# A change to a kernel

A Trainium2 kernel in raw Bass. Each change is traced through the code before it is run; then its result is given, and at the end why.

## The inputs

From the reference program:

~~~python
kernel_name = 'mk_metaformer_d4_conv_nhwc128_r4_e77193'
~~~

The reference program's inputs, by name, type and shape:

~~~text
x: float32 [2, 32, 32, 32]
L0_conv_in_proj_w: float32 [128, 32]
L0_conv_conv_w: float32 [64, 1, 3, 3]
L0_conv_conv_b: float32 [64]
L0_conv_x_proj_w: float32 [4, 40, 64]
L0_conv_dt_projs_w: float32 [4, 64, 8]
L0_conv_dt_projs_b: float32 [4, 64]
L0_conv_A_logs: float32 [256, 16]
L0_conv_Ds: float32 [256]
L0_conv_ln_w: float32 [64]
L0_conv_ln_b: float32 [64]
L0_conv_out_proj_w: float32 [32, 64]
L0_ffn_W: float32 [32, 32]
L0_ffn_V: float32 [32, 32]
L0_ffn_gamma: float32 [32]
L0_ffn_beta: float32 [32]
L1_conv_W: float32 [3, 3, 32, 32]
L1_conv_beta: float32 [3]
L1_conv_v: float32 [3]
L1_conv_bias: float32 [3]
L1_ffn_gate_w: float32 [16, 32]
L1_ffn_gate_b: float32 [16]
L1_ffn_weight1: float32 [16, 33, 128]
L1_ffn_weight2: float32 [16, 129, 32]
L2_conv_coefs: float32 [32, 32, 15]
L2_conv_bias: float32 [1, 1, 1, 32]
L2_conv_diag_bias: float32 [1, 1, 1, 32]
L2_ffn_W: float32 [32, 32]
L2_ffn_V: float32 [32, 32]
L2_ffn_gamma: float32 [32]
L2_ffn_beta: float32 [32]
L3_conv_Wq: float32 [32, 32]
L3_conv_Wk: float32 [32, 32]
L3_conv_Wv: float32 [32, 32]
L3_conv_pos1: float32 [1, 1, 2, 64, 64]
L3_conv_pos2: float32 [1, 1, 2, 16, 16]
L3_conv_pos3: float32 [1, 1, 2, 256, 256]
L3_conv_pos4: float32 [1, 1, 2, 4, 4]
L3_conv_Wo: float32 [32, 32]
L3_conv_bo: float32 [32]
L3_ffn_gate_w: float32 [16, 32]
L3_ffn_gate_b: float32 [16]
L3_ffn_weight1: float32 [16, 33, 128]
L3_ffn_weight2: float32 [16, 129, 32]
~~~

## The kernel

This version passes the check below. Parts that the changes do not touch are left out, as marked.

~~~python
import itertools
import numpy as np
import concourse.bass as bass
from concourse import mybir
from contextlib import ExitStack
F32 = mybir.dt.float32
BF16 = mybir.dt.bfloat16
I32 = mybir.dt.int32
ACT = mybir.ActivationFunctionType
ALU = mybir.AluOpType
AX_X = mybir.AxisListType.X
NB, SIDE, C = 2, 32, 32
T = SIDE * SIDE
R = NB * C
D = 64
NS = 16
WIN = 8
NW = (SIDE // WIN) ** 2
POS = WIN * WIN
L = NB * POS
RANK = 8
BANK = 512
E, HID, TOPK = 16, 128, 8
MARK = -3e38
NLEV = 5
# ... lines 26 to 43 left out
def build_program(nc, io):
    with ExitStack() as ctx:
        sig = Signals(nc, ctx)
        chain_n = {"dve": 0, "act": 0, "pool": 0}
        def sb(name, shape, dt=F32, stack=ctx):
            return stack.enter_context(nc.sbuf_tensor(name, shape, dt))
        def ps(name, shape, dt=F32, stack=ctx):
            return stack.enter_context(nc.psum_tensor(name, shape, dt))
        def chain(eng, name):
            c = Chain(eng, sig["chain_" + name])
            c.n = chain_n[name]
            return c
        def unchain(c, name):
            chain_n[name] = c.n
        ident = sb("ident", [128, 128])
        ones64 = sb("ones64", [R, R])
        eps6 = sb("eps6", [128, 1])
        eps5 = sb("eps5", [128, 1])
# ... lines 62 to 66 left out
        ln_warm = sb("ln_warm", [128, 1])
        stream = sb("stream", [128, BANK], BF16)
        def keep_streaming(pe, dump, n):
            for _ in range(n):
                pe.matmul(dump, stream[:, 0:128], stream[:], start=True, stop=True)
        ln_uses = [0]
        class Norm:
# ... lines 74 to 84 left out
            def turn(self, pe, h, j):
                t = (4 * h + j) * 128
                ins = pe.transpose(self.turned[h][:, j * R:(j + 1) * R], x[:, t:t + 128], ident[0:R, 0:R])
                if j == 3:
                    ins.then_inc(sig["ln_turned"], 1)
            def turn_back(self, pe, h, j):
                if j == 0:
                    pe.wait_ge(*self.at("ln_scaled", h))
                ins = pe.transpose(self.back[h][:, j * 128:(j + 1) * 128], xn_tok[:, 4 * h + j], ident[:])
# ... lines 94 to 102 left out
            def dve(self, dve):
                by_token = lambda t: t.rearrange("p (g c) -> p g c", c=C)
                spread = lambda t: t.rearrange("p (g a) -> p g a", a=1).broadcast_to([128, 4 * NB, C])
                tok = lambda h: xn_tok[:, 4 * h:4 * h + 4].rearrange("p j r -> p (j r)")
# ... lines 107 to 138 left out
        with ExitStack() as st:
            x_tok = sb("x_tok", [128, T // 128, NB, C], stack=st)
            p_x = ps("p_x", [R, T], stack=st)
            with nc.Block() as block:
                @block.sync
                def _(sp):
                    sp.dma_start(ident[:], io["ident"]).then_inc(sig["load_const"], 16)
                    for b in range(NB):
                        sp.dma_start(x_tok[:, :, b, :], io["x"][b].rearrange("(j p) c -> p j c", p=128)).then_inc(sig["load_x"], 16)
                    sp.wait_ge(sig["load_const"], 16)
                @block.gpsimd
                def _(pool):
                    pool.memset(eps6[:], 1e-6)
                    pool.memset(eps5[:], 1e-5)
                    pool.memset(ones64[:], 1.0)
                    pool.memset(stream[:], 1.0)
                @block.tensor
                def _(pe):
                    pe.wait_ge(sig["load_x"], 32)
                    pe.wait_ge(sig["load_const"], 16)
                    for j in range(T // 128):
                        last = pe.transpose(p_x[:, j * 128:(j + 1) * 128], x_tok[:, j].rearrange("p b c -> p (b c)"), ident[:])
                    last.then_inc(sig["x_turned"], 1)
                @block.vector
                def _(dve):
                    dve.wait_ge(sig["x_turned"], 1)
                    dve.tensor_copy(x[:], p_x[:])
        with ExitStack() as st:
            z_gate = sb("z_gate", [128, T], stack=st)
            seq = sb("seq", [128, 2, NW, L], stack=st)
            conv = sb("conv", [128, NW, POS], stack=st)
# ... lines 170 to 176 stand in the diff
            b_parts = sb("b_parts", [96, 2, NW * L], BF16, stack=st)
# ... lines 178 to 184 stand in the diff
                b_conv = sb("b_conv", [128, 1], stack=s2)
                w_bc = sb("w_bc", [128, 2, D], stack=s2)
                xw = sb("xw", [RANK, 4, D], stack=s2)
                dtw = sb("dtw", [RANK, 4, D], stack=s2)
                b_dt = sb("b_dt", [128, 2], stack=s2)
                w_dt = sb("w_dt", [128, 2, 128], stack=s2)
# ... lines 191 to 198 stand in the diff
                    p_v = ps("p_v", [128, T], stack=s3)
                    p_z = ps("p_z", [128, T], stack=s3)
                    norm = Norm(p_a, p_b, eps6)
                    MID = SIDE // 2
                    tap_rows = lambda k, y0, n: padded[:, k // 3 + y0:k // 3 + y0 + n, k % 3:k % 3 + SIDE]
                    taps = step[:].rearrange("p k n -> p (k n)")[:, 0:9 * 128].rearrange("p (k m) -> p k m", k=9)
                    with nc.Block() as block:
                        @block.sync
                        def _(sp):
                            for t, n in ((w_in, "w_in"), (w_conv, "w_conv"), (b_conv, "b_conv"), (decay, "a_log")):
                                sp.dma_start(t[:], io[n]).then_inc(sig["load_in"], 16)
                            for t, n in ((w_bc, "w_bc"), (xw, "xw"), (dtw, "dtw"), (b_dt, "b_dt"), (perm, "perm"),
                                         (skip, "skip"), (pick_f, "pick"), (w_out, "w_out"),
                                         (ln_w, "ln_w"), (ln_b, "ln_b"), (unperm, "unperm")):
                                sp.dma_start(t[:] if t is not pick_f else t, io[n]).then_inc(sig["load_scan"], 16)
                            sp.wait_ge(sig["load_scan"], 16 * 11)
                        @block.gpsimd
                        def _(pool):
                            pool.memset(padded[:], 0.0).then_inc(sig["border_zero"], 1)
                            pool.memset(w_dt[:], 0.0)
                            pool.wait_ge(sig["load_in"], 64)
                            for k in range(9):
                                last = pool.tensor_scalar(taps[:, k], ident[:], w_conv[:, k:k + 1], None, ALU.mult)
                            last.then_inc(sig["taps"], 1)
# ... lines 223 to 251 left out
                        def _(act):
# ... lines 253 to 255 left out
                            for h in range(2):
                                act.wait_ge(sig["xv"], h + 1)
                                act.activation(padded[:, 1 + 16 * h:17 + 16 * h, 1:1 + SIDE],
                                               p_v[:, h * BANK:(h + 1) * BANK].rearrange("p (y x) -> p y x", y=16),
                                               ACT.Copy).then_inc(sig["padded_in"], 1)
# ... lines 261 to 265 left out
                            def gate(wy, src):
                                dst = conv[:, 4 * wy:4 * wy + 4].rearrange("p w (y x) -> p y w x", y=WIN)
                                act.activation(dst, src.rearrange("p y (w x) -> p y w x", w=4), ACT.Silu, bias=b_conv[:, 0:1])
# ... lines 269 to 277 left out
                with ExitStack() as s3:
                    p_t = ps("p_t", [L, NW * D], stack=s3)
                    p_w = ps("p_w", [128, 128], stack=s3)
                    p_s = ps("p_s", [128, 4, BANK], stack=s3)
                    NPAIR = NW // 2
                    ln_one = sb("ln_one", [128, 2], stack=s2)
                    with nc.Block() as block:
                        @block.gpsimd
# ... lines 286 to 291 stand in the diff
                                for b in range(NB):
                                    rows = slice(b * D, (b + 1) * D)
                                    last = pe.matmul(p_t[b * POS:(b + 1) * POS, w * D:(w + 1) * D], conv[rows, w], ident[rows, rows],
                                                     start=True, stop=True)
                                if w % 8 == 7:
# ... lines 297 to 301 left out
                            for i in range(NPAIR):
                                pe.wait_ge(sig["tok_copied"], i // 4 + 1)
# ... lines 304 to 315 left out
                        def _(dve):
                            for h in range(2):
                                dve.wait_ge(sig["tok_turned"], h + 1)
                                dve.tensor_copy(tok[:, 8 * h:8 * h + 8].rearrange("p w d -> p (w d)"), p_t[:, h * BANK:(h + 1) * BANK]).then_inc(sig["tok_copied"], 1)
                            dve.wait_ge(sig["step_weight"], 1)
                            for back in range(2):
                                rows = slice(back * D, (back + 1) * D)
# ... lines 323 to 328 left out
                        def _(act):
                            for i in range(1, NPAIR, 2):
                                act.wait_ge(sig["seq_made"], i + 1)
                                copy_seq(i, act.copy).then_inc(sig["seq_copied_odd"], 1)
                with ExitStack() as s3:
# ... lines 334 to 344 left out
                    seqf = seq[:].rearrange("p k w l -> p k (w l)")
                    with nc.Block() as block:
# ... lines 347 to 379 left out
                        def _(dve):
                            for i in range(NCH + 1):
# ... lines 382 to 385 left out
                                if 1 <= i <= 4:
                                    own = cols(i - 1)[1]
                                    dve.wait_ge(sig["part_hi"], i)
                                    dve.tensor_tensor(rest[:, own], p_bc[:, i - 1], part[0][:, own], ALU.subtract).then_inc(sig["rest"], 1)
                                if i < NCH:
                                    dve.wait_ge(sig["kept"], i + 1)
                                    dve.tensor_tensor(drive[:, k, c], ex[:, k, c], drive[:, k, c], ALU.subtract).then_inc(sig["lost"], 1)
# ... lines 393 to 400 left out
                                if 1 <= i <= 4:
                                    dve.wait_ge(sig["part_mid"], i)
                                    dve.tensor_tensor(part[2][:, own], rest[:, own], part[1][:, own], ALU.subtract).then_inc(sig["part_lo"], 1)
# ... lines 404 to 408 left out
                            for m in range(4):
                                k, c = wide(m)
                                dve.wait_ge(sig["log1"], 2 * m + 2)
                                dve.scalar_tensor_tensor(step[:, k, c], step[:, k, c], ln_one[:, 0:1], above[:, k, c],
                                                         ALU.subtract, ALU.add).then_inc(sig["softplus"], 1)
# ... lines 414 to 416 left out
                        def _(sp):
                            for i, s in enumerate(("part_hi", "part_mid", "part_lo")):
                                sp.wait_ge(sig[s], 4)
                                for k in range(2):
                                    for dst, row in ((b_parts, 0), (c_parts, 32)):
                                        sp.dma_start(dst[32 * i:32 * i + 32, k], part[i][k * R + row:k * R + row + 32]).then_inc(sig["parts_stacked"], 16)
# ... lines 423 to 453 stand in the diff
                                if not on_pool(u):
                                    if u >= 2:
                                        pe.wait_ge(sig["scanned"], u - 1)
                                    for h in range(2):
                                        c = slice(c0 + h * BANK, c0 + (h + 1) * BANK)
                                        last = pe.matmul(p_bb[:, u % 2, h * BANK:(h + 1) * BANK], pick[:, n], b_parts[:, k, c], start=True, stop=True)
                                    last.then_inc(sig["b_spread"], 1)
                                if u >= 1:
                                    pe.wait_ge(sig["p_cb_read"], cb_uses(u))
                                for h in range(2):
# ... lines 464 to 479 stand in the diff
                                for h in range(2):
# ... lines 481 to 488 stand in the diff
                            if u >= 2:
                                act.wait_ge(sig["scanned"], u - 1)
                            src = step[:, k, c0:c0 + UC].rearrange("p (w l) -> p w l", l=L)
                            zero = d_a[:, u % 2].rearrange("p (w l) -> p w l", l=L)
                            dst = p_bb[:, u % 2].rearrange("p (w l) -> p w l", l=L) if on_pool(u) else zero
# ... lines 494 to 499 stand in the diff
                            act.activation(cb[:, u % RING], p_cb[:], ACT.Copy).then_inc(sig["p_cb_read"], 1)
                            if u % SHARE == 0:
                                act.wait_ge(sig["p_cb_made"], cb_uses(u) + 2)
# ... lines 503 to 515 stand in the diff
                                dve.wait_ge(sig["b_spread"], spread_before(u) + 1)
                                dve.tensor_tensor(p_bb[:, u % 2], drive[:, k, c0:c0 + UC], p_bb[:, u % 2], ALU.mult).then_inc(sig["d_bu"], 1)
                            dve.wait_ge(sig["d_a"], u + 1)
                            if u >= RING:
                                dve.wait_ge(sig["hc"], u - RING + 1)
                            if on_pool(u):
                                dve.wait_ge(sig["d_a_zero"], u // SHARE + 1)
                                dve.wait_ge(sig["d_bu_pool"], u // SHARE + 1)
                                decays, inputs = p_bb[:, u % 2], d_bu_of(u)
                            else:
# ... lines 526 to 534 stand in the diff
                        for u in range(NU):
                            if u in (2, 2 + NS):
                                c = slice(u // NS * UC, (u // NS + 1) * UC)
                                pool.tensor_tensor(drive[:, 1, c], step[:, 1, c], seqf[:, 1, c], ALU.mult)
                            if u % SHARE == 0:
                                k, c0, n = unit(u + SHARE - 1)
                                pool.wait_ge(sig["p_cb_read"], cb_uses(u) + 2)
                                pool.tensor_tensor(d_bu_of(u), drive[:, k, c0:c0 + UC], d_bu_of(u), ALU.mult).then_inc(sig["d_bu_pool"], 1)
                            pool.wait_ge(sig["scanned"], u + 1)
                            pool.wait_ge(sig["p_cb_read"], cb_uses(u) + 1)
# ... lines 545 to 647 stand in the diff
    keep_streaming, stream = loc["keep_streaming"], loc["stream"]
    x, xn, ident, eps5, eps6, ones64, xn_tok = (loc[k] for k in ("x", "xn", "ident", "eps5", "eps6", "ones64", "xn_tok"))
    ln_sq = loc["ln_sq"]
    def halves():
        return [(h, slice(h * BANK, (h + 1) * BANK)) for h in range(2)]
    def recurrent(tag, swept, use, beside):
# ... lines 654 to 656 left out
        with ExitStack() as st:
# ... lines 658 to 665 left out
            with ExitStack() as s2:
# ... lines 667 to 672 left out
                with nc.Block() as block:
                    @block.sync
                    def _(sp):
                        for t, src in ((w, io[tag + "_W"]), (v, io[tag + "_V"]), (gb, io[tag + "_gb"])):
                            sp.dma_start(t[:], src).then_inc(s("load"), 16)
                        beside.load(sp)
                        sp.wait_ge(*at("load", 48))
                    @block.tensor
                    def _(pe):
# ... lines 682 to 684 left out
                        for h, c in halves():
                            for b in range(NB):
                                rows = slice(b * C, (b + 1) * C)
# ... lines 688 to 718 left out
                    def _(act):
                        norm.act(act)
                        act.wait_ge(*at("stats", 1))
                        act.activation(mv[hi, 4:5], mv[hi, 1:2], ACT.Sqrt, bias=eps5[hi, 0:1]).then_inc(s("sd"), 1)
                        if swept:
                            beside.act_root(act, p_a)
                        act.wait_ge(*at("shift", 1))
                        for h, c in halves():
                            act.activation(by_batch[hi, c, 0], p_w[quarter(0, h), 0], ACT.Identity, bias=mv[hi, 6:7], scale=mv[hi, 5:6])
                    @block.gpsimd
                    def _(pool):
                        pool.memset(yx[0:C, 0:NB * T], 0.0)
            with ExitStack() as s2:
# ... lines 732 to 779 left out
                        def _(act):
                            for t in range(T):
                                act.wait_ge(s("preact"), t + 1)
                                act.activation(yx[0:C, NB * (t + 1):NB * (t + 2)], p_step[:, t % 2], ACT.Sigmoid).then_inc(s("state"), 1)
                        @block.vector
                        def _(dve):
                            dve.wait_ge(s("state"), HALF)
                            front.add_states(dve, 0)
                            front.dve(dve)
                            dve.wait_ge(s("state"), BULK)
                            front.add_states(dve, 1)
                            front.dve_bulk(dve)
                        @block.gpsimd
                        def _(pool):
                            front.pool(pool)
                    front.rest(p_z)
                else:
# ... lines 797 to 799 left out
                    NSEG = T // SEG
# ... lines 801 to 807 left out
                    def flock(i, f, at):
                        total = NSEG - SWEEPS + 1 + i // SEG
                        first, end = (0, NSEG // 2) if f == 0 else (NSEG // 2, total)
# ... lines 811 to 868 left out
                def _(dve):
                    dve.tensor_tensor(x[0:C], x[0:C], by_batch[0:C, 1:T + 1, 0], ALU.add)
                    dve.wait_ge(*at("moved", 1))
                    dve.tensor_tensor(x[C:R], x[C:R], xn[C:R], ALU.add)
                @block.scalar
                def _(act):
                    act.activation(xn[C:R], by_batch[0:C, 1:T + 1, 1], ACT.Copy).then_inc(s("moved"), 1)
# ... lines 876 to 970 left out
            def _(pool):
                pool.memset(pad1[:], 0.0).then_inc(sig["bin_zero"], 1)
# ... lines 973 to 988 left out
            def _(act):
                norm.act(act)
                for n in range(NACT):
                    act.wait_ge(sig["act_in"], n + 1)
                    act.activation(sg[:, n], sg[:, n], ACT.Sign).then_inc(sig["act_sign"], 1)
                act.wait_ge(sig["acts"], 1)
                act.copy(further, inner).then_inc(sig["acts_further"], 1)
# ... lines 996 to 1018 left out
    def experts(tag, use):
# ... lines 1020 to 1022 left out
        G = NB * E
        NTG = T // 128
        with ExitStack() as st:
            gate = sb(tag + "gate", [R, G], stack=st)
# ... lines 1027 to 1053 left out
                def _(sp):
                    for t, n in ((gate, tag + "_gate"), (gate_b, tag + "_gate_b"), (w1, tag + "_w1"), (w2, tag + "_w2"), (b2, tag + "_b2"), (own, "own")):
                        sp.dma_start(t[:], io[n]).then_inc(s("load"), 16)
                    sp.dma_start(pooled[3 * C:], io["own_one"]).then_inc(s("load"), 16)
                    sp.wait_ge(*at("load", 112))
                @block.gpsimd
                def _(pool):
                    pool.memset(pooled[0:3 * C], 0.0).then_inc(s("zeros"), 1)
# ... lines 1062 to 1154 left out
            def _(sp):
                sp.dma_start(ew[:], io["eq_w"]).then_inc(sig["load_eq"], 16)
                sp.dma_start(eb[:], io["eq_b"]).then_inc(sig["load_eq"], 16)
                sp.wait_ge(sig["load_eq"], 32)
# ... lines 1159 to 1186 left out
            def _(act):
                norm.act(act)
# ... lines 1189 to 1216 left out
    with ExitStack() as st:
        NTG = T // 128
        HEADS = 2
        HC = C // 4 // HEADS
# ... lines 1221 to 1233 left out
        centre = sb("centre", [R, 2, 128], stack=st)
# ... lines 1235 to 1247 left out
        NU, FIRST, EARLY = len(units), 6, 7
# ... lines 1249 to 1293 left out
        def score(pe, dst, u, j, n=0):
# ... lines 1295 to 1328 left out
        class Front:
# ... lines 1330 to 1626 left out
            def rest(self, p_z):
# ... lines 1628 to 1632 left out
                RUNS = ((2, 0, 0, 8), (0, 0, 8, 12), (0, 1, 12, 16), (2, 1, 16, 24))
# ... lines 1634 to 1645 left out
                with nc.Block() as block:
# ... lines 1647 to 1782 left out
                    def _(dve):
# ... lines 1784 to 1828 left out
                        def divide(i):
# ... lines 1830 to 1832 left out
                            src = ring(f"o{i}").rearrange("p (t j c) -> p t j c", t=4, c=32)
# ... lines 1834 to 1866 left out
                    def _(act):
# ... lines 1868 to 1888 left out
                        def copy_run(i):
                            g, half, _, _ = RUNS[i]
# ... lines 1891 to 1894 left out
                            src = ring(f"b{i}")[0:32].rearrange("p (u v y x) -> p u v y x", v=SIDE // side, y=side, x=side)
                            dst = og[:, i % 2].rearrange("p (u y v x) -> p u v y x", v=SIDE // side, y=side, x=side)
# ... lines 1897 to 1966 left out
    with ExitStack() as st:
        o_tok = sb("o_tok", [128, T // 128, NB, C], stack=st)
        p_o = ps("fp_o", [128, T // 128 * R], stack=st)
        with nc.Block() as block:
            @block.tensor
            def _(pe):
                for j in range(T // 128):
                    last = pe.transpose(p_o[:, j * R:(j + 1) * R], x[:, j * 128:(j + 1) * 128], ident[0:R, 0:R])
                last.then_inc(sig["out_turned"], 1)
            @block.vector
            def _(dve):
                dve.wait_ge(sig["out_turned"], 1)
                dve.tensor_copy(o_tok[:].rearrange("p j b c -> p (j b c)"), p_o[:]).then_inc(sig["out_tok"], 1)
            @block.sync
            def _(sp):
                sp.wait_ge(sig["out_tok"], 1)
                for b in range(NB):
                    sp.dma_start(io["out"][b].rearrange("(j p) c -> p j c", p=128), o_tok[:, :, b, :]).then_inc(sig["stored"], 16)
                sp.wait_ge(sig["stored"], 32)
def scan_orders():
# ... lines 1987 to 1999 left out
    rows = [(b, int(q)) for q in along for b in range(NB)]
    cols = [(b, int(q) % WIN * WIN + int(q) // WIN) for q in along for b in range(NB)]
    return [rows, cols, rows[::-1], cols[::-1]]
def constants():
# ... lines 2004 to 2017 left out
    centre = np.zeros((NB, C, 2, NB, 2, C), np.float32)
# ... lines 2019 to 2040 left out
    return np.concatenate([v, v], axis=0)
# ... lines 2042 to 2047 left out
def pack(i):
# ... lines 2049 to 2057 left out
    for back in range(2):
        for kl in range(2):
            for t in range(2):
                w_bc[back, :, kl, t, back, :] = xp[2 * back + kl, RANK + t * NS:RANK + (t + 1) * NS].T
    a["w_bc"] = w_bc.reshape(2 * D, 2, 4 * NS)
    a["xw"] = xp[:, :RANK].transpose(1, 0, 2)
# ... lines 2064 to 2070 stand in the diff
    for l in ("L0", "L2"):
        a[l + "_W"] = twice(i[l + "_ffn_W"].T)
        v = np.zeros((2 * C, 128), np.float32)
        v[:C, :C] = i[l + "_ffn_V"].T
        v[C:, :C] = np.eye(C, dtype=np.float32)
# ... lines 2076 to 2152 left out
~~~

## The check

Each version is built for the chip and then run in the instruction-level simulator with its race detector on. The run must end, and the outputs must be finite and agree with the reference within bounds. A version can fail by a data race, a semaphore race, a deadlock, NaN or inf, wrong values, a read of memory that it has not written, or a refusal by the build. The simulator fills memory that was never written with NaN and refuses most reads of bytes that still belong to an earlier tile.

## Change 1, to the kernel above

~~~diff
--- before.py
+++ after.py
@@ -170,7 +170,9 @@
             w_out = sb("w_out", [128, R], stack=st)
             ln_w = sb("ln_w", [128, 1], stack=st)
             ln_b = sb("ln_b", [128, 1], stack=st)
-            skip = sb("skip", [128, 2], stack=st)
+            skip = sb("skip", [L, 4, D], stack=st)
+            tok_skip = sb("tok_skip", [L, NW, D], stack=st)
+            y_l = sb("y_l", [L, 4, NW, D], stack=st)
             unperm = sb("unperm", [L, 4, L], stack=st)
             step = sb("step", [128, 2, NW * L], stack=st)
             drive = sb("drive", [128, 2, NW * L], stack=st)
@@ -178,7 +180,8 @@
             c_parts = sb("c_parts", [96, 2, NW * L], BF16, stack=st)
             decay = sb("decay", [128, 2, NS], stack=st)
             pick = sb("pick", [96, NS, 128], BF16, stack=st)
-            y_seq = sb("y_seq", [128, 2, NW * L], stack=st)
+            tok = sb("tok", [L, NW, D], stack=st)
+            zeros = sb("zeros", [128, 128], BF16, stack=st)
             with ExitStack() as s2:
                 w_in = sb("w_in", [R, 2, 128], stack=s2)
                 w_conv = sb("w_conv", [128, 9], stack=s2)
@@ -191,8 +194,7 @@
                 perm = sb("perm", [L, 4, L], stack=s2)
                 padded = sb("padded", [128, SIDE + 2, SIDE + 2], stack=s2)
                 acc = sb("acc", [128, SIDE // 2, SIDE], stack=s2)
-                pick_f = y_seq[0:96, 0].rearrange("p (n m) -> p n m", n=NS)
-                tok = sb("tok", [L, NW, D], stack=s2)
+                pick_f = y_l[0:96, 0:2].rearrange("p k w d -> p (k w d)").rearrange("p (n m) -> p n m", n=NS)
                 with ExitStack() as s3:
                     p_a = ps("p_a", [128, T], stack=s3)
                     p_b = ps("p_b", [128, T], stack=s3)
@@ -286,6 +288,13 @@
                         def _(pool):
                             pool.tensor_copy(pick[:], pick_f)
                             pool.memset(ln_one[:], 0.0)
+                            pool.memset(zeros[:], 0.0)
+                            pool.tensor_tensor(skip[:, 0:2], skip[:, 0:2], skip[:, 2:4], ALU.add).then_inc(sig["skip_pairs"], 1)
+                            pool.wait_ge(sig["skip_pairs"], 1)
+                            pool.tensor_tensor(skip[:, 0], skip[:, 0], skip[:, 1], ALU.add).then_inc(sig["skip_pairs"], 1)
+                            pool.wait_ge(sig["skip_pairs"], 2)
+                            pool.wait_ge(sig["tok_copied"], 2)
+                            pool.tensor_tensor(tok_skip[:], tok[:], skip[:, 0:1].broadcast_to([L, NW, D]), ALU.mult)
                         @block.tensor
                         def _(pe):
                             for w in range(NW):
@@ -423,31 +432,62 @@
                             sp.wait_ge(sig["parts_stacked"], 192)
             with ExitStack() as s2:
                 UC = NW * L // 2
+                HW8 = NW // 2
                 RING = 3
                 p_bb = ps("p_bb", [128, 2, UC], stack=s2)
                 p_cb = ps("p_cb", [128, UC], stack=s2)
-                p_y = ps("p_y", [128, UC], stack=s2)
+                p_y = ps("p_y", [L, HW8, 128], stack=s2)
                 d_a = sb("d_a", [128, 2, UC], stack=s2)
                 hs = sb("hs", [128, RING, UC], stack=s2)
                 cb = sb("cb", [128, RING, UC], stack=s2)
                 hc = sb("hc", [128, RING, UC], stack=s2)
                 d_bu = sb("d_bu", [128, 2, UC], stack=s2)
+                y_raw = sb("y_raw", [L, HW8, D], stack=s2)
+                y_tok = sb("y_tok", [L, NW, D], stack=s2)
+                y_sq = sb("y_sq", [L, NW, D], stack=s2)
+                stat = sb("stat", [L, 3, NW], stack=s2)
+                y_img = sb("y_img", [128, SIDE, SIDE], stack=s2)
+                p_img = p_bb[:, 0]
+                p_o = p_bb[:, 1]
+                p_late = p_cb[:, BANK:2 * BANK].rearrange("p (w d) -> p w d", d=D)
                 NU = 4 * NS
                 SHARE = 4
+                VISITS = (53, 55, 58, 61)
+                PER_VISIT = HW8 // len(VISITS)
                 def on_pool(u):
                     return u % SHARE == SHARE - 1
                 def spread_before(u):
                     return u - u // SHARE
                 def cb_uses(u):
-                    return u + (u + SHARE - 1) // SHARE
+                    return u + (u + SHARE - 1) // SHARE + sum(v < u for v in VISITS)
                 def d_bu_of(u):
                     return d_bu[:, u // SHARE % 2]
                 def unit(u):
                     g, n = divmod(u, NS)
                     return g // 2, (g % 2) * UC, n
+                def group_out(g, w, n):
+                    return y_l[:].rearrange("p (b k) w d -> p k w b d", b=2)[:, g // 2, HW8 * (g % 2) + w:HW8 * (g % 2) + w + n]
+                def group_in(w, n):
+                    return p_y[:, w:w + n].rearrange("p w (b d) -> p w b d", b=2)
                 with nc.Block() as block:
                     @block.tensor
                     def _(pe):
+                        def sum_states(v, w, n):
+                            for j in range(w, w + n):
+                                last = pe.matmul(p_y[:, j], hc[:, v % RING, j * L:(j + 1) * L], ident[:],
+                                                 start=False, stop=(v % NS == NS - 1 and j % 4 == 3))
+                            return last
+                        def clear_sums():
+                            for w in (0, 4):
+                                pe.matmul(p_y[:, w:w + 4].rearrange("p w d -> p (w d)"), zeros[:], stream[:], start=True, stop=False)
+                        def in_order(dst, w, n, orders, first, skips, last):
+                            out = dst.rearrange("p w d -> p (w d)")
+                            if skips:
+                                pe.matmul(out, ident[:], tok_skip[:, w:w + n].rearrange("p w d -> p (w d)"), start=first, stop=False)
+                            for i, k in enumerate(orders):
+                                ins = pe.matmul(out, unperm[:, k], y_l[:, k, w:w + n].rearrange("p w d -> p (w d)"),
+                                                start=(first and not skips and i == 0), stop=(last and i == len(orders) - 1))
+                            return ins
                         for u in range(NU + RING):
                             if u < NU:
                                 k, c0, n = unit(u)
@@ -464,16 +504,21 @@
                                     c = slice(c0 + h * BANK, c0 + (h + 1) * BANK)
                                     last = pe.matmul(p_cb[:, h * BANK:(h + 1) * BANK], pick[:, n], c_parts[:, k, c], start=True, stop=True)
                                 last.then_inc(sig["p_cb_made"], 1)
+                            if u == NU + RING - 2:
+                                pe.wait_ge(sig["p_cb_read"], cb_uses(NU))
+                                in_order(p_late, HW8, HW8, (0, 2), True, True, False)
                             if u >= RING:
                                 v = u - RING
-                                n = v % NS
-                                if n == 0 and v:
+                                if v % NS == 0 and v:
                                     pe.wait_ge(sig["y_read"], v // NS)
+                                if v % NS == 0:
+                                    clear_sums()
                                 pe.wait_ge(sig["hc"], v + 1)
-                                for h in range(2):
-                                    c = slice(h * BANK, (h + 1) * BANK)
-                                    last = pe.matmul(p_y[:, c], ident[:], hc[:, v % RING, c], start=(n == 0), stop=(n == NS - 1))
-                                last.then_inc(sig["y_summed"], 1)
+                                if v < NU - 1:
+                                    sum_states(v, 0, HW8).then_inc(sig["y_summed"], 1)
+                                else:
+                                    for w in (0, 4):
+                                        sum_states(v, w, 4).then_inc(sig["y_last"], 1)
                             if u < NU and u % SHARE == 0:
                                 k, c0, n = unit(u + SHARE - 1)
                                 pe.wait_ge(sig["p_cb_read"], cb_uses(u) + 1)
@@ -481,8 +526,33 @@
                                     c = slice(c0 + h * BANK, c0 + (h + 1) * BANK)
                                     last = pe.matmul(p_cb[:, h * BANK:(h + 1) * BANK], pick[:, n], b_parts[:, k, c], start=True, stop=True)
                                 last.then_inc(sig["p_cb_made"], 1)
+                            if u in VISITS:
+                                w = PER_VISIT * VISITS.index(u)
+                                pe.wait_ge(sig["y_read"], 3)
+                                pe.wait_ge(sig["p_cb_read"], cb_uses(u) + 1)
+                                in_order(p_cb[:, 0:PER_VISIT * D].rearrange("p (w d) -> p w d", d=D), w, PER_VISIT, range(4), True, True, True).then_inc(sig["p_cb_made"], 1)
+                        for i, w in enumerate((0, 4)):
+                            pe.wait_ge(sig["y_last_read"], i + 1)
+                            last = in_order(p_late[:, w:w + 4], HW8 + w, 4, (1, 3), False, False, w == 4)
+                        last.then_inc(sig["y_in_order"], 1)
+                        for h in range(2):
+                            pe.wait_ge(sig["y_normed"], h + 1)
+                            for w in range(HW8 * h, HW8 * (h + 1)):
+                                for b in range(NB):
+                                    rows = slice(b * POS, (b + 1) * POS)
+                                    last = pe.matmul(p_img[b * D:(b + 1) * D, w * POS:(w + 1) * POS], y_tok[rows, w], ident[rows, rows], start=True, stop=True)
+                            last.then_inc(sig["y_turned"], 1)
+                            if h == 0:
+                                keep_streaming(pe, p_y[:, 0:4].rearrange("p w d -> p (w d)"), 5)
+                        for h in range(2):
+                            pe.wait_ge(sig["y_gated"], h + 1)
+                            pe.matmul(p_o[0:R, h * BANK:(h + 1) * BANK], w_out[:], y_img[:, 16 * h:16 * h + 16].rearrange("p y x -> p (y x)"),
+                                      start=True, stop=True).then_inc(sig["mixed"], 1)
                     @block.scalar
                     def _(act):
+                        def read_y(g):
+                            act.wait_ge(sig["y_summed"], (g + 1) * NS)
+                            act.copy(group_out(g, 0, HW8), group_in(0, HW8)).then_inc(sig["y_read"], 1)
                         act.wait_ge(sig["first_decay_zero"], 1)
                         for u in range(NU):
                             k, c0, n = unit(u)
@@ -494,6 +564,8 @@
                             if on_pool(u):
                                 act.activation(dst[:, :, 0:1], zero[:, :, 0:1], ACT.Copy).then_inc(sig["d_a_zero"], 1)
                             act.activation(dst[:, :, 1:L], src[:, :, 1:L], ACT.Exp, scale=decay[:, k, n:n + 1]).then_inc(sig["d_a"], 1)
+                            if u >= NS and u % NS == RING:
+                                read_y(u // NS - 1)
                             act.wait_ge(sig["p_cb_made"], cb_uses(u) + 1)
                             if u >= RING:
                                 act.wait_ge(sig["hc"], u - RING + 1)
@@ -503,13 +575,37 @@
                                 if u >= 2 * SHARE:
                                     act.wait_ge(sig["scanned"], u - SHARE)
                                 act.activation(d_bu_of(u), p_cb[:], ACT.Copy).then_inc(sig["p_cb_read"], 1)
+                            if u in VISITS:
+                                w = PER_VISIT * VISITS.index(u)
+                                act.wait_ge(sig["p_cb_made"], cb_uses(u) + 2)
+                                act.activation(y_raw[:, w:w + PER_VISIT].rearrange("p w d -> p (w d)"), p_cb[:, 0:PER_VISIT * D], ACT.Copy).then_inc(sig["p_cb_read"], 1)
+                        act.activation(ln_warm[:], eps5[:], ACT.Sqrt)
+                        def squares(h):
+                            w = slice(HW8 * h, HW8 * (h + 1))
+                            act.wait_ge(sig["y_centred"], h + 1)
+                            act.activation(y_sq[:, w], y_tok[:, w], ACT.Square).then_inc(sig["y_squared"], 1)
+                        def roots(h):
+                            w = slice(HW8 * h, HW8 * (h + 1))
+                            act.wait_ge(sig["y_sqsum"], h + 1)
+                            act.activation(stat[:, 2, w], stat[:, 1, w], ACT.Sqrt, bias=eps5[:, 0:1], scale=1.0 / D).then_inc(sig["y_sd"], 1)
+                        def scale_shift(h):
+                            act.wait_ge(sig["y_turned"], h + 1)
+                            for wy in (2 * h, 2 * h + 1):
+                                src = p_img[:, 4 * wy * POS:(4 * wy + 4) * POS].rearrange("p (w y x) -> p y w x", w=4, y=WIN)
+                                dst = y_img[:, WIN * wy:WIN * wy + WIN].rearrange("p y (w x) -> p y w x", w=4)
+                                act.activation(dst, src, ACT.Identity, bias=ln_b[:, 0:1], scale=ln_w[:, 0:1]).then_inc(sig["y_scaled"], 1)
+                        squares(0)
+                        roots(0)
+                        for i, w in enumerate((0, 4)):
+                            act.wait_ge(sig["y_last"], i + 1)
+                            act.copy(group_out(3, w, 4), group_in(w, 4)).then_inc(sig["y_last_read"], 1)
+                        squares(1)
+                        scale_shift(0)
+                        roots(1)
+                        scale_shift(1)
                     @block.vector
                     def _(dve):
-                        def read_y(g):
-                            k, c0, _ = unit(g * NS)
-                            dve.wait_ge(sig["y_summed"], (g + 1) * NS)
-                            dve.scalar_tensor_tensor(y_seq[:, k, c0:c0 + UC], seqf[:, k, c0:c0 + UC], skip[:, k:k + 1], p_y[:],
-                                                     ALU.mult, ALU.add).then_inc(sig["y_read"], 1)
+                        link = chain(dve, "dve")
                         for u in range(NU):
                             k, c0, n = unit(u)
                             if not on_pool(u):
@@ -526,9 +622,37 @@
                                 dve.wait_ge(sig["d_bu"], spread_before(u) + 1)
                                 decays, inputs = d_a[:, u % 2], p_bb[:, u % 2]
                             dve.tensor_tensor_scan(hs[:, u % RING], decays, inputs, 0.0, ALU.mult, ALU.add).then_inc(sig["scanned"], 1)
-                            if u >= NS and u % NS == 1:
-                                read_y(u // NS - 1)
-                        read_y(3)
+                        half = lambda h: slice(HW8 * h, HW8 * (h + 1))
+                        spread = lambda n, w: stat[:, n, w].rearrange("p (w a) -> p w a", a=1).broadcast_to([L, HW8, D])
+                        def centre(h, src):
+                            w = half(h)
+                            link(dve.tensor_reduce(stat[:, 0, w], src, AX_X, ALU.add))
+                            link(dve.tensor_scalar(stat[:, 0, w], stat[:, 0, w], 1.0 / D, None, ALU.mult))
+                            dve.tensor_tensor(y_tok[:, w], src, spread(0, w), ALU.subtract).then_inc(sig["y_centred"], 1)
+                        def normalise(h):
+                            w = half(h)
+                            dve.wait_ge(sig["y_squared"], h + 1)
+                            dve.tensor_reduce(stat[:, 1, w], y_sq[:, w], AX_X, ALU.add).then_inc(sig["y_sqsum"], 1)
+                            dve.wait_ge(sig["y_sd"], h + 1)
+                            link(dve.reciprocal(stat[:, 2, w], stat[:, 2, w]))
+                            dve.tensor_tensor(y_tok[:, w], y_tok[:, w], spread(2, w), ALU.mult).then_inc(sig["y_normed"], 1)
+                        def gate(h):
+                            dve.wait_ge(sig["y_scaled"], 2 * h + 2)
+                            v = y_img[:, 16 * h:16 * h + 16]
+                            dve.tensor_tensor(v, v, z_gate[:, h * BANK:(h + 1) * BANK].rearrange("p (y x) -> p y x", y=16), ALU.mult).then_inc(sig["y_gated"], 1)
+                        dve.wait_ge(sig["p_cb_read"], cb_uses(VISITS[-1] + 1))
+                        centre(0, y_raw[:])
+                        normalise(0)
+                        dve.wait_ge(sig["y_in_order"], 1)
+                        centre(1, p_late)
+                        normalise(1)
+                        gate(0)
+                        gate(1)
+                        for h in range(2):
+                            c = slice(h * BANK, (h + 1) * BANK)
+                            dve.wait_ge(sig["mixed"], h + 1)
+                            dve.tensor_tensor(x[:, c], x[:, c], p_o[0:R, c], ALU.add)
+                        unchain(link, "dve")
                     @block.gpsimd
                     def _(pool):
                         pool.memset(d_a[:].rearrange("p u (w l) -> p (u w) l", l=L)[:, :, 0:1], 0.0).then_inc(sig["first_decay_zero"], 1)
@@ -545,103 +669,6 @@
                             if u >= RING:
                                 pool.wait_ge(sig["y_summed"], u - RING + 1)
                             pool.tensor_tensor(hc[:, u % RING], hs[:, u % RING], cb[:, u % RING], ALU.mult).then_inc(sig["hc"], 1)
-            with ExitStack() as s2:
-                y_l = sb("y_l", [L, 4, NW, D], stack=s2)
-                y_tok = sb("y_tok", [L, NW, D], stack=s2)
-                y_sq = sb("y_sq", [L, NW, D], stack=s2)
-                stat = sb("stat", [L, 3, NW], stack=s2)
-                y_img = sb("y_img", [128, SIDE, SIDE], stack=s2)
-                p_tr = ps("p_tr", [128, 4, BANK], stack=s2)
-                p_tok = ps("p_tok", [L, NW * D], stack=s2)
-                p_o = ps("p_o", [128, T], stack=s2)
-                yv = y_seq[:].rearrange("p k (w l) -> p k w l", l=L)
-                NTR = 2 * NW // 4
-                p_img = p_tr[:, 0:2].rearrange("p h n -> p (h n)")
-                with nc.Block() as block:
-                    def group(i):
-                        return i % 4 // 2, 8 * (i // 4) + 4 * (i % 2)
-                    @block.tensor
-                    def _(pe):
-                        for i in range(NTR):
-                            k, w0 = group(i)
-                            if i >= 4:
-                                pe.wait_ge(sig["yl_copied_even" if i % 2 == 0 else "yl_copied_odd"], (i - 4) // 2 + 1)
-                            for j in range(4):
-                                last = pe.transpose(p_tr[:, i % 4, j * 128:(j + 1) * 128], yv[:, k, w0 + j], ident[:])
-                            last.then_inc(sig["yl_turned"], 1)
-                        for h in range(2):
-                            pe.wait_ge(sig["yl_copied_even"], NTR // 4 * (h + 1))
-                            pe.wait_ge(sig["yl_copied_odd"], NTR // 4 * (h + 1))
-                            for k in range(4):
-                                last = pe.matmul(p_tok[:, h * BANK:(h + 1) * BANK], unperm[:, k],
-                                                 y_l[:, k, 8 * h:8 * h + 8].rearrange("p w d -> p (w d)"), start=(k == 0), stop=(k == 3))
-                            last.then_inc(sig["y_in_order"], 1)
-                        keep_streaming(pe, p_o[:, 0:BANK], 16)
-                        for w in range(NW):
-                            if w % 8 == 0:
-                                pe.wait_ge(sig["y_normed"], w // 8 + 1)
-                            for b in range(NB):
-                                rows = slice(b * POS, (b + 1) * POS)
-                                last = pe.matmul(p_img[b * D:(b + 1) * D, w * POS:(w + 1) * POS], y_tok[rows, w], ident[rows, rows], start=True, stop=True)
-                            if w % 8 == 7:
-                                last.then_inc(sig["y_turned"], 1)
-                        for h in range(2):
-                            pe.wait_ge(sig["y_gated"], h + 1)
-                            pe.matmul(p_o[0:R, h * BANK:(h + 1) * BANK], w_out[:], y_img[:, 16 * h:16 * h + 16].rearrange("p y x -> p (y x)"),
-                                      start=True, stop=True).then_inc(sig["mixed"], 1)
-                    def copy_yl(i, copy):
-                        k, w = group(i)
-                        return copy(y_l[:].rearrange("p (b k) w d -> p k w b d", b=2)[:, k, w:w + 4],
-                                    p_tr[:, i % 4].rearrange("p (w b d) -> p w b d", w=4, b=2))
-                    @block.vector
-                    def _(dve):
-                        link = chain(dve, "dve")
-                        for i in range(0, NTR, 2):
-                            dve.wait_ge(sig["yl_turned"], i + 1)
-                            copy_yl(i, dve.tensor_copy).then_inc(sig["yl_copied_even"], 1)
-                        in_half = [slice(8 * h, 8 * h + 8) for h in range(2)]
-                        pt = p_tok[:].rearrange("p (w d) -> p w d", d=D)
-                        spread = lambda n, w: stat[:, n, w].rearrange("p (w a) -> p w a", a=1).broadcast_to([L, NW // 2, D])
-                        for h, w in enumerate(in_half):
-                            dve.wait_ge(sig["y_in_order"], h + 1)
-                            link(dve.tensor_reduce(stat[:, 0, w], pt[:, w], AX_X, ALU.add))
-                            link(dve.tensor_scalar(stat[:, 0, w], stat[:, 0, w], 1.0 / D, None, ALU.mult))
-                            dve.tensor_tensor(y_tok[:, w], pt[:, w], spread(0, w), ALU.subtract).then_inc(sig["y_centred"], 1)
-                        for h, w in enumerate(in_half):
-                            dve.wait_ge(sig["y_squared"], h + 1)
-                            dve.tensor_reduce(stat[:, 1, w], y_sq[:, w], AX_X, ALU.add).then_inc(sig["y_sqsum"], 1)
-                        for h, w in enumerate(in_half):
-                            dve.wait_ge(sig["y_sd"], h + 1)
-                            link(dve.reciprocal(stat[:, 2, w], stat[:, 2, w]))
-                            dve.tensor_tensor(y_tok[:, w], y_tok[:, w], spread(2, w), ALU.mult).then_inc(sig["y_normed"], 1)
-                        for h in range(2):
-                            dve.wait_ge(sig["y_scaled"], 2 * h + 2)
-                            v = y_img[:, 16 * h:16 * h + 16]
-                            dve.tensor_tensor(v, v, z_gate[:, h * BANK:(h + 1) * BANK].rearrange("p (y x) -> p y x", y=16), ALU.mult).then_inc(sig["y_gated"], 1)
-                        for h in range(2):
-                            c = slice(h * BANK, (h + 1) * BANK)
-                            dve.wait_ge(sig["mixed"], h + 1)
-                            dve.tensor_tensor(x[:, c], x[:, c], p_o[0:R, c], ALU.add)
-                        unchain(link, "dve")
-                    @block.scalar
-                    def _(act):
-                        for i in range(1, NTR, 2):
-                            act.wait_ge(sig["yl_turned"], i + 1)
-                            copy_yl(i, act.copy).then_inc(sig["yl_copied_odd"], 1)
-                        act.activation(ln_warm[:], eps5[:], ACT.Sqrt)
-                        for h in range(2):
-                            w = slice(8 * h, 8 * h + 8)
-                            act.wait_ge(sig["y_centred"], h + 1)
-                            act.activation(y_sq[:, w], y_tok[:, w], ACT.Square).then_inc(sig["y_squared"], 1)
-                        for h in range(2):
-                            w = slice(8 * h, 8 * h + 8)
-                            act.wait_ge(sig["y_sqsum"], h + 1)
-                            act.activation(stat[:, 2, w], stat[:, 1, w], ACT.Sqrt, bias=eps5[:, 0:1], scale=1.0 / D).then_inc(sig["y_sd"], 1)
-                        for wy in range(SIDE // WIN):
-                            act.wait_ge(sig["y_turned"], wy // 2 + 1)
-                            src = p_img[:, 4 * wy * POS:(4 * wy + 4) * POS].rearrange("p (w y x) -> p y w x", w=4, y=WIN)
-                            dst = y_img[:, WIN * wy:WIN * wy + WIN].rearrange("p y (w x) -> p y w x", w=4)
-                            act.activation(dst, src, ACT.Identity, bias=ln_b[:, 0:1], scale=ln_w[:, 0:1]).then_inc(sig["y_scaled"], 1)
         more(nc, io, locals())
 def more(nc, io, loc):
     ctx, sig, sb, ps, chain, unchain, Norm = (loc[k] for k in ("ctx", "sig", "sb", "ps", "chain", "unchain", "Norm"))
@@ -2064,7 +2091,7 @@
     a["dtw"] = i[p + "dt_projs_w"].transpose(2, 0, 1)
     a["b_dt"] = i[p + "dt_projs_b"].reshape(2, 2, D).transpose(0, 2, 1).reshape(128, 2)
     a["a_log"] = i[p + "A_logs"].reshape(2, 2, D, NS).transpose(0, 2, 1, 3).reshape(128, 2, NS)
-    a["skip"] = i[p + "Ds"].reshape(2, 2, D).transpose(0, 2, 1).reshape(128, 2)
+    a["skip"] = np.broadcast_to(i[p + "Ds"].reshape(1, 4, D), (L, 4, D))
     a["w_out"] = two(i[p + "out_proj_w"].T)
     a["ln_w"] = twice(i[p + "ln_w"].reshape(D, 1))
     a["ln_b"] = twice(i[p + "ln_b"].reshape(D, 1))
~~~

### Trace

1. The diff, hunk by hunk.
 - Buffers: `skip` becomes [L,4,D]. `tok_skip`, `y_l`, `tok` and `zeros` join `st`; `y_seq` goes; `pick_f` views `y_l`.
 - Setup block: Pool fills `zeros`, folds `skip`, and writes `tok_skip`, using a new semaphore `skip_pairs`.
 - Scan block, PE: `p_y` is [L,8,128]. It adds `clear_sums`, `sum_states`, four visits into `p_cb` bank 0, `p_late` in `p_cb` bank 1, and the LN tail.
 - Scan block, ACT: it takes over `read_y`, plus the visit copies and the LN steps, with `y_last` and `y_last_read`.
 - Scan block, DVE: LN tail, gate and residual. The separate last block is removed.
 - `pack`: `skip` is broadcast to (L,4,D).

2. Sizes. NW=16, L=128, UC=1024, HW8=8, NU=64. PSUM holds `p_bb` 8 KiB, `p_cb` 4 KiB and `p_y` 4 KiB: exactly 16 KiB. The printed scan-phase SBUF tensors come to about 104 KiB for `st` and 66 KiB for `s2`, and the visible outer tensors are small, so there is ample room under about 208 KiB. The log phase between has tensors on omitted lines; its growth is about 5 KiB and no total can be formed.

3. `pick_f`: `y_l[0:96, 0:2]` flattens to 2·16·64 = 2048 = NS·128. It is loaded by DMA in the first block and copied into `pick` in the next. `y_l` is first written by ACT in the scan block. No overlap.

4. Are the Pool additions ordered? `skip[:, 0:2] += skip[:, 2:4]` increments `skip_pairs` to 1, which Pool waits for; the second sum makes 2, waited again before `tok_skip`. `tok` comes from DVE, and `pool.wait_ge(sig["tok_copied"], 2)` covers both halves. DVE's copies do not depend on Pool. Operands are all SBUF, so GpSimd's ban on PSUM is kept. `skip[:,0:1]` is [L,1,D], broadcast to [L,16,D]. The load is covered by the `load_scan` wait at 176 in the earlier block.

5. Is the skip algebra right? Formerly each order added D_k times its sequence, and `unperm` returned that to token order. Summing the four gives (ΣD_k)·tok, provided `unperm` undoes `perm`. `tok` has rows (b,pos) and columns (w,d), the layout `y_tok[rows, w]` uses afterwards. The packed array indexes Ds by order, as `xp[2*back+kl]` does. The values agree.

6. Accumulation in `p_y`. At v=0,16,32,48 `clear_sums` issues zeros×stream with `start=True` over each 512-column bank: data 0, bits set. Both operands are written in earlier blocks. Each `sum_states` matmul is `start=False`, output [128,128] inside one bank, `hc` slice as stationary, `ident` moving: it adds the transpose of the product. The Trainium skill's PSUM page says a matmul without `first_mm` adds where the bit is set, so sixteen additions are right. Starting each 128-column slice afresh would have cleared neighbours' bits; the one clear per bank avoids that. `stop` only lands on the last matmul of a bank, and that page reports no effect of `last_mm`.

7. Layout. `p_y[l,w,(b d)]` goes to `y_l` order 2b+k, windows 8(g%2)... For g=3: orders 1 and 3, windows 8–15. For g=1: orders 0 and 2, windows 8–15. Groups 0 and 2 fill windows 0–7.

8. Could `read_y` on ACT deadlock? g=0 is read at u=19 and waits `y_summed` 16, reached at PE's u=18. PE at u=19 first issues the C spread, then waits `y_read` 1 before clearing. ACT's u=19 path before `read_y` needs `scanned` 18, which needs PE work of u≤17. At u=51 the same holds: `y_summed` 48 comes at PE u=50. Pool unit 18 needs `y_summed` 16, and unit 19 needs 17, which follows the read. No cycle.

9. `p_cb` counts. `cb_uses(u) = u + (u+3)//4 + visits before u`. At u=53: 53+14+0=67. PE's C spread waits 67, makes 68; the visit waits 68, makes 69; ACT copies C at made ≥68, the visit at ≥69. At u=54: 54+14+1=69, the wait matches. Visits 53, 55, 58 and 61 are none of them multiples of 4, so never share `cb_uses(u)+1` with the B spread. At u=56: 56+14+2=72; the B spread waits 73, and Pool waits 74 for its copy. Consistent.

10. Visit waits: PE at 53 waits `y_read` 3, made by ACT at u=51, then `p_cb_read` 68, made in ACT's u=53 after `scanned` 52 and `hc` 51. Those need PE only up to earlier units, and `b_spread(53)` was issued beforehand. It proceeds. All four orders, windows 0–7 are complete at `y_read` 3. Each visit covers two windows, `y_raw` thus 0–7.

11. DVE starts `centre(0, y_raw)` at `p_cb_read` ≥ `cb_uses(62)` = 62+16+4 = 82: C copies 0–61 (62), B copies (16), visits (4). The 82nd is the visit at u=61. Exact.

12. `p_late` at u=65 waits `cb_uses(64)` = 84, so every `p_cb` copy is done. The `tok_skip` matmul has start=True over the whole bank, then orders 0 and 2 add. The tail adds orders 1 and 3 per four windows after `y_last_read` 1 and 2. No start intervenes in that bank. The last matmul has stop=True.

13. Group 3. v=63 is at u=66: windows 0–3 (bank 0) then 4–7 (bank 1), each raising `y_last`. ACT reads bank 0 while PE may write bank 1: separate banks. ACT writes `y_l` windows 12–15 while PE may read 8–11: disjoint. Pool's largest `y_summed` wait is 61, and `y_summed` reaches 63, so moving v=63 to `y_last` starves nobody.

14. Tail ordering. ACT: squares(0), roots(0), y_last copies, squares(1), scale_shift(0), roots(1), scale_shift(1). DVE: centre(0), normalise(0), wait `y_in_order`, centre(1), normalise(1), gates, residual. squares(0) needs `y_centred` 1; roots(0) needs `y_sqsum` 1; `y_normed` 1 follows `y_sd` 1. PE needs `y_last_read` 2, then gives `y_in_order`; then `y_turned` 1 with `y_normed` 1. squares(1) gets `y_centred` 2; roots(1) gets `y_sqsum` 2; PE gets `y_normed` 2; scale_shift(1) gets `y_turned` 2. Each `y_scaled` half gives 2, waited at 2 and 4. No circle.

15. Do the reused PSUM regions collide? `p_img` is `p_bb[:,0]`, `p_o` is `p_bb[:,1]`. PE has waited `hc` 64, hence `scanned` 64, so every scan has finished reading. Half 1 of `p_img` is another bank from the half ACT reads. `keep_streaming` writes `p_y` bank 0 after `y_last_read` 2. DVE reads `p_late` after `y_in_order`, and PE writes nothing there again.

16. Same-engine DVE hazards: reduce, scale and subtract are joined by `link`; `y_tok` is overwritten only after `y_squared`; reciprocal is linked before its use. Subtracting from `p_late` has one PSUM operand. The removed block's waits on `yl_*` guarded `p_tr`, which is gone; its LN waits survive.

17. The definitions of `Signals` and the end of `pack` are left out; three semaphores leave and three enter. Nothing printed breaks, so a pass is expected. The riskiest access is `p_late` filled in `p_cb` before the last group, closed by `pe.wait_ge(sig["p_cb_read"], cb_uses(NU))` and `y_last_read`.

Verdict before the run: it passes the check (chance of passing: 83 in 100).

### Result

The version passed the check. It also gave the right result on a Trainium2 chip.

## Why change 1 passed

A near version deadlocked:

~~~text
DeadlockException: Deadlock detected!
simulate(): machine quiescent with 9 timeline(s) still parked — deadlock:
  Core 0: ACT waits for PE, PE waits for ACT.
  The program has branches, so an instruction said to be still to come may never run.
  Core 0: ACT is stuck at I-1995 (Activation, kernel.py:581): p_cb_made (Sem146) is 64 and must be >= 65. PE I-1391 (Matmult, kernel.py:488) would add 1, but comes 5 instructions after I-1386, where PE is stuck; 19 more instructions would add to it.
[cut]
~~~

From that version to this one:

~~~diff
--- before.py
+++ after.py
@@ -453,5 +453,5 @@
                 NU = 4 * NS
                 SHARE = 4
-                VISITS = (50, 54, 58, 62)
+                VISITS = (53, 55, 58, 61)
                 PER_VISIT = HW8 // len(VISITS)
                 def on_pool(u):
~~~

The place most easily broken is the first entry of `VISITS`. In a visit PE runs `pe.wait_ge(sig["y_read"], 3)`. Only ACT's `read_y(2)` raises that count to 3, under `if u >= NS and u % NS == RING`, at u=51. ACT is an in-order queue, so a visit copy placed before u=51 blocks the read that PE waits for.

The near version put the first visit at u=50. There `cb_uses(50)` = 50 + 13 + 0 = 63. The C spread brings `p_cb_made` to 64, and ACT's visit copy waits for `cb_uses(u) + 2` = 65. The message shows exactly that: 64, "must be >= 65", with I-1391, likely the visit's last matmul, five instructions after PE's stuck point. PE's stuck wait is not named; by the code it is likely `y_read` 3.

With `VISITS = (53, 55, 58, 61)` ACT reaches u=51 first. `y_summed` 48 comes from PE at u=50, so `read_y(2)` proceeds, and the visit at 53 finds `y_read` at 3. The deciding rule comes from the code: the first visit must not come before u = 3·NS + RING = 51, where ACT's loop runs `read_y(2)` ahead of its visit copy. The run passed, on the chip too.

The trace in hindsight. Step 10 decided it: "PE at 53 waits `y_read` 3, made by ACT at u=51", the very order the near version broke. The recounts hold: 67 at u=53, 69 at u=54, 72 at u=56, 82 for the norm's start, 84 for `p_late`. No count or order in the steps is false. Step 16 is incomplete where it says the `yl_*` waits guarded `p_tr`: the `yl_copied_even` and `yl_copied_odd` waits before the `unperm` matmuls also guarded `y_l`, which stays and is now covered by `y_read` and `y_last_read`. Step 17 named `p_late` as the riskiest access; the near run points to the visits instead, which steps 9 and 10 had closed. Step 5's "provided `unperm` undoes `perm`" rested on left-out lines, as did step 2's untotalled space and step 17's `Signals`; the pass settles these for this version.

To carry over. When one engine's queue both supplies a count and waits on work that another engine gates by that count, place the wait after the supplying instruction: here no visit index may be below the u at which `read_y(2)` runs.
